# A change to a kernel

A Trainium2 kernel in raw Bass. Each change is traced through the code before it is run; then its result is given, and at the end why.

## The inputs

From the reference program:

~~~python
kernel_name = 'mk_gnn_resnorm_d2_gnn_r8_fb1a2a'
~~~

The reference program's inputs, by name, type and shape:

~~~text
x: float32 [12500, 128]
src: int32 [400000]
dst: int32 [400000]
edge_attr_64: float32 [400000, 64]
L0_gnn_W: float32 [128, 128]
L0_gnn_b: float32 [128]
L1_gnn_W: float32 [128, 128]
L1_gnn_att_src: float32 [128]
L1_gnn_att_dst: float32 [128]
L1_gnn_bias: float32 [128]
L1_gnn_We: float32 [64, 128]
L1_gnn_be: float32 [128]
~~~

## The kernel

This version passes the check below. Parts that the changes do not touch are left out, as marked.

~~~python
from contextlib import ExitStack
import concourse.bass as bass
from concourse import mybir
F32 = mybir.dt.float32
BF16 = mybir.dt.bfloat16
I32 = mybir.dt.int32
ALU = mybir.AluOpType
ACT = mybir.ActivationFunctionType
AX_X = mybir.AxisListType.X
P = 128
CHUNKS = 2
GE = CHUNKS * P
U = 8
# ... lines 14 to 16 left out
SLOPE = 0.2
# ... lines 18 to 24 left out
def after(eng, sem, count):
    if isinstance(count, int) and count <= 0:
        return
    eng.wait_ge(sem, count)
# ... lines 29 to 40 left out
def live(i, u, unroll, lag, total):
    return not isinstance(i, int) or 0 <= unroll * i + u - lag < total
def build(nc, x, src, dst, w0, b0, w1, att_src, att_dst, bias, out):
    N, D = x.shape
    E = src.shape[0]
    ET = E // P
    ETP = cdiv(ET, HT * HB) * HT * HB
    NB = cdiv(N, P)
    STEPS = cdiv(NB + 1, STEP)
    NC = STEPS * STEP
    NP = NC * P
    G = E // GE + NB
    G = cdiv(G, U) * U
# ... lines 54 to 62 left out
    def step_rows(t, s):
        return t[bass.ds(s * (STEP * P), STEP * P), :].rearrange("(q p) f -> p q f", p=P)
    def block_of(eng, g):
        return eng.value_load(group_block[0:1, BO + g:BO + g + 1], min_val=0, max_val=NB)
    def blocks_from(eng, engine, g, n):
        return nc.values_load_multi_w_load_instructions(
            group_block[0:1, bass.ds(BO + g, n)], engines=[engine], min_val=0, max_val=NB,
            skip_runtime_bounds_check_because="they are counts of at most NB ones")[1]
    with ExitStack() as ctx:
        def sb(name, shape, dt=F32, to=ctx):
            return to.enter_context(nc.sbuf_tensor(name, shape, dt))
        def psum(name, shape, dt=F32, to=ctx):
            return to.enter_context(nc.psum_tensor(name, shape, dt))
        def sem(name):
            return ctx.enter_context(nc.semaphore(name))
# ... lines 78 to 84 left out
        before = sb("before", [P, P])
# ... lines 86 to 90 left out
        group_block = sb("group_block", [1, BO + G], I32)
        group_edge = sb("group_edge", [1, G], I32)
        node3 = sb("node3", [P, NC, 3])
# ... lines 94 to 106 left out
        with ExitStack() as ph:
# ... lines 108 to 121 left out
            with nc.Block() as block:
# ... lines 123 to 153 left out
                def _(dve):
# ... lines 155 to 166 left out
                    nc.vector.tensor_scalar(before[:, :], earlier[:, :], TINY, 1.0, ALU.mult, ALU.add).then_inc(s_const, 1)
# ... lines 168 to 176 left out
                    dve.wait_ge(s_const, 12)
                    dve.wait_ge(s_split, 2)
                    def onehot(i, u):
                        b = HB * i + u
                        after(dve, s_counted, b - HB + 1)
                        for k, at, n in ((0, 0, P), (1, P, NB)):
                            last = nc.vector.tensor_tensor(
                                onehots[:, u, at:at + n, :], iota_rep[:, 0:n, :],
                                lohi[:, k, None, bass.ds(b * HT, HT)].broadcast_to([P, n, HT]), ALU.is_equal)
                        last.then_inc(s_onehot, 1)
                    ticks(dve, BATCHES, HB, 0, onehot)
                    high = ~(P - 1)
                    dve.wait_ge(s_load[1], 16)
                    nc.vector.tensor_scalar(bits[:, 1, :], dst_i[:, :], high, None, ALU.bitwise_and).then_inc(s_bits, 1)
                    nc.vector.tensor_scalar(bits[:, 2, :], src_i[:, :], high, None, ALU.bitwise_and).then_inc(s_bits, 1)
                    dve.wait_ge(s_bits, 4)
                    nc.vector.tensor_copy(parts[:, 0, :, 1], bits[:, 1, :]).then_inc(s_cast, 1)
                    nc.vector.tensor_copy(parts[:, 1, :, 1], bits[:, 0, :]).then_inc(s_cast, 1)
                    nc.vector.tensor_copy(parts[:, 0, :, 0], bits[:, 2, :]).then_inc(s_cast, 1)
                    dve.wait_ge(s_cast, 3)
                    nc.vector.tensor_scalar(bits[:, 0, :], src_i[:, :], P - 1, None, ALU.bitwise_and).then_inc(s_bits, 1)
                    dve.wait_ge(s_bits, 5)
                    nc.vector.tensor_copy(parts[:, 1, :, 0], bits[:, 0, :]).then_inc(s_cast, 1)
                    nc.vector.memset(pad_parts[:, 0, :, 0], float(N // P * P)).then_inc(s_cast, 1)
                    nc.vector.memset(pad_parts[:, 1, :, 0], float(N % P)).then_inc(s_cast, 1)
                    nc.vector.memset(pad_parts[:, 0, :, 1], float(2 * NP)).then_inc(s_cast, 1)
                    nc.vector.memset(pad_parts[:, 1, :, 1], 0.0).then_inc(s_cast, 1)
                    dve.wait_ge(s_counted, BATCHES)
                    nc.vector.tensor_copy(hist[:, 0:NB], ps_hist[:, :]).then_inc(s_hist, 1)
                @block.tensor
                def _(pe):
                    def count(i, u):
                        b = HB * i + u
                        pe.wait_ge(s_onehot, b + 1)
                        for j in range(HT):
                            last = nc.tensor.matmul(
                                ps_hist[:, :], onehots[:, u, 0:P, j], onehots[:, u, P:P + NB, j],
                                start=isinstance(i, int) and i == 0 and u == 0 and j == 0,
                                stop=isinstance(i, int) and b == BATCHES - 1 and j == HT - 1,
                                skip_group_check=True)
                        last.then_inc(s_counted, 1)
                    for t in range(HB):
                        count(0, t)
                    with pe.Fori(1, BATCHES // HB - 1) as i:
                        for u in range(HB):
                            count(i, u)
                    for u in range(HB):
                        count(BATCHES // HB - 1, u)
        s_w = sems("s_w_", 4)
        s_x = sems("s_x_", 2)
        s_xpad = sem("s_xpad")
        s_xt = sem("s_xt")
        s_xtc = sem("s_xtc")
        s_xw = sem("s_xw")
        s_xb = sem("s_xb")
        s_y = sem("s_y")
        s_deg = sem("s_deg")
        s_sqrt = sem("s_sqrt")
        s_dis = sem("s_dis")
        s_cnt = sem("s_cnt")
        s_ng = sem("s_ng")
        s_incl = sem("s_incl")
        s_past = sem("s_past")
        s_tab = sem("s_tab")
        s_tabc = sem("s_tabc")
# ... lines 242 to 248 stand in the diff
        with ExitStack() as ph:
            w0_sb = sb("w0_sb", [P, D], F32, ph)
            b0_bc = sb("b0_bc", [P, D], F32, ph)
            xs = sb("xs", [P, 2, STEP, D], F32, ph)
            xT = sb("xT", [P, 2, STEP * P], F32, ph)
            xb = sb("xb", [P, 2, STEP, D], F32, ph)
            root = sb("root", [P, NC], F32, ph)
            gi = sb("gi", [P, G], I32, ph)
            gf = sb("gf", [P, G], F32, ph)
            past = sb("past", [P, G], F32, ph)
            edge_base = sb("edge_base", [1, G], F32, ph)
            ng_i = sb("ng_i", [P, 2], I32, ph)
            ng = sb("ng", [P, 4], F32, ph)
            ps_xt = [psum(f"ps_xt{k}", [P, STEP * P], F32, ph) for k in range(2)]
            ps_xw = [psum(f"ps_xw{k}", [P, STEP, D], F32, ph) for k in range(2)]
            ps_cnt = psum("ps_cnt", [P, 2], F32, ph)
            ps_tab = psum("ps_tab", [P, GW], F32, ph)
            with nc.Block() as block:
                @block.gpsimd
                def _(pool):
                    nc.gpsimd.iota(gi[:, :], [[1, G]], base=0, channel_multiplier=0).then_inc(s_giota, 1)
                @block.sync
                def _(sp):
                    sp.dma_start(w0_sb[:, :], w0).then_inc(s_w[0], 16)
                    sp.dma_start(b0_bc[:, :], b0.rearrange("(o f) -> o f", o=1).broadcast_to([P, D])
                                 ).then_inc(s_w[1], 16)
                    def load(i, u):
                        s = 2 * i + u
                        after(sp, s_xt, s - 1)
                        if isinstance(i, int) and s == STEPS - 1:
                            sp.wait_ge(s_xpad, 1)
                            q = TAIL // P
                            if q:
                                sp.dma_start(xs[:, u, 0:q, :], x[N - TAIL:N - TAIL + q * P, :].rearrange(
                                    "(q p) f -> p q f", p=P)).then_inc(s_x[u], 16)
                            sp.dma_start(xs[0:TAIL - q * P, u, q, :], x[N - TAIL + q * P:N, :]).then_inc(s_x[u], 16)
                        else:
                            sp.dma_start(xs[:, u, :, :], step_rows(x, s)).then_inc(s_x[u], 16)
                    ticks(sp, STEPS, 2, 0, load)
                @block.tensor
                def _(pe):
                    pe.matmul(ps_cnt[0:NB, 0:1], hist[:, 0:NB], ones[:, 0:1], start=True, stop=True).then_inc(s_cnt, 1)
                    pe.wait_ge(s_ng, 3)
                    pe.matmul(ps_cnt[0:NB, 1:2], upto[0:NB, 0:NB], ng[0:NB, 1:2], start=True,
                              stop=True).then_inc(s_incl, 1)
                    pe.wait_ge(s_past, 1)
                    for c in range(GPARTS):
                        w = min(GW, G - c * GW)
                        for r, col in enumerate((ones[0:NB, 0:1], ng[0:NB, 2:3])):
                            after(pe, s_tabc, 2 * c + r)
                            pe.matmul(ps_tab[0:1, 0:w], col, past[0:NB, c * GW:c * GW + w], start=True,
                                      stop=True).then_inc(s_tab, 1)
                    def step(i, u):
                        s = 2 * i + u
                        if live(i, u, 2, 0, STEPS):
                            last = isinstance(i, int) and s == STEPS - 1
                            pe.wait_ge(s_x[u], 16 * (i + 1) + (16 if last and TAIL // P else 0))
                            after(pe, s_xtc, s - 1)
                            for q in range(STEP):
                                t = pe.transpose(ps_xt[u][:, q * P:(q + 1) * P], xs[:, u, q, :], ident[:, :])
                            t.then_inc(s_xt, 1)
                        if live(i, u, 2, 1, STEPS):
                            v = 1 - u
                            pe.wait_ge(s_xtc, s)
                            after(pe, s_xb, s - 2)
                            if isinstance(i, int) and s == 1:
# ... lines 315 to 321 left out
                def _(act):
                    act.wait_ge(s_deg, 1)
                    nc.scalar.activation(root[:, :], dis[:, :], ACT.Sqrt).then_inc(s_sqrt, 1)
                    def copy(i, u):
                        s = 2 * i + u
                        act.wait_ge(s_xt, s + 1)
                        after(act, s_xw, s - 1)
# ... lines 329 to 331 left out
                def _(dve):
# ... lines 333 to 343 left out
                    nc.vector.scalar_tensor_tensor(out=ng[0:NB, 2:3], in0=ng[0:NB, 1:2], scalar=-float(GE),
                                                   in1=ng[0:NB, 0:1], op0=ALU.mult, op1=ALU.add).then_inc(s_ng, 1)
# ... lines 346 to 353 left out
                    nc.vector.tensor_scalar(edge_base[0:1, :], gf[0:1, :], float(GE), None,
                                            ALU.mult).then_inc(s_past, 1)
                    dve.wait_ge(s_past, 2)
                    for c in range(GPARTS):
                        w = min(GW, G - c * GW)
# ... lines 359 to 371 left out
                    def scale(i, u):
# ... lines 373 to 377 left out
                        nc.vector.tensor_tensor(
                            y[:, bass.ds(s * (STEP * P), STEP * P)].rearrange("p (q f) -> p q f", f=D), xb[:, u, :, :],
                            dis[:, bass.ds(s * STEP, STEP)].unsqueeze(2).broadcast_to([P, STEP, D]),
                            ALU.mult).then_inc(s_y, 1)
# ... lines 382 to 404 left out
        s_msgc = sem("s_msgc")
        s_saved = sem("s_saved")
        s_scat = [sems(f"s_scat{v}_", CHUNKS) for v in range(4)]
        def copy_of(u, j):
            return (CHUNKS * u + j) % COPIES
        with ExitStack() as ph:
            rows = sb("rows", [2, U, GE, 2], BF16, ph)
            ones_bf = sb("ones_bf", [2, P], BF16, ph)
            cols = sb("cols", [P, U, 2 * CHUNKS], F32, ph)
            oh = sb("oh", [P, 2, CHUNKS, P], BF16, ph)
            same = sb("same", [P, 2, CHUNKS, P], BF16, ph)
            dup = sb("dup", [P, 2, CHUNKS], F32, ph)
            dup_i = sb("dup_i", [P, 2, CHUNKS], I32, ph)
            later = sb("later", [P, 2, CHUNKS], F32, ph)
            idx = sb("idx", [P, 4, CHUNKS], I32, ph)
            mix = sb("mix", [P, 2, CHUNKS * P], F32, ph)
            msg = sb("msg", [P, 4, CHUNKS, D], F32, ph)
            ps_bc = [psum(f"ps_bc{k}", [P, 512], F32, ph) for k in range(2)]
            ps_mix = [psum(f"ps_mix{k}", [P, CHUNKS * P], F32, ph) for k in range(2)]
            ps_msg = [psum(f"ps_msg{k}", [P, CHUNKS, D], F32, ph) for k in range(2)]
            with nc.Block() as block:
                @block.sync
                def _(sp):
                    def load(i, u):
                        g = U * i + u
                        first = sp.value_load(group_edge[0:1, bass.ds(g, 1)], min_val=0, max_val=E)
                        after(sp, s_bc, g - U + 1)
                        sp.dma_start(rows[:, u, :, :].rearrange("o e c -> o (e c)"),
                                     edges[:, bass.ds(first, GE), :].rearrange("o e c -> o (e c)")
                                     ).then_inc(s_row[u], 16)
                    ticks(sp, G, U, 0, load)
                @block.tensor
                def _(pe):
                    pe.wait_ge(s_ones, 1)
                    LB = 2
                    def tick(i, u, blocks=None):
                        t = U * i + u
                        if live(i, u, U, 0, G):
                            ps = ps_bc[u % 2]
                            after(pe, s_oh, t - 1)
                            pe.wait_ge(s_row[u], 16 * (i + 1))
                            for c in range(2):
                                for j in range(CHUNKS):
                                    k = GE + CHUNKS * c + j
                                    pe.matmul(ps[:, k:k + 1], rows[:, u, j * P:(j + 1) * P, c], ones_bf[:, 0:1],
                                              start=True, stop=True)
                            pe.matmul(ps[:, 0:GE], ones_bf[:, :], rows[:, u, :, 0], start=True,
                                      stop=True).then_inc(s_bc, 1)
                        if live(i, u, U, 1, G):
                            v = (u - 1) % 2
                            after(pe, s_mixc, t - 2)
                            pe.wait_ge(s_oh, t)
                            for j in range(CHUNKS):
                                m = pe.matmul(ps_mix[v][:, j * P:(j + 1) * P], oh[:, v, j, :], same[:, v, j, :],
                                              start=True, stop=True)
                            m.then_inc(s_mix, 1)
                        if live(i, u, U, LB, G):
                            v = u % 2
                            b = blocks[u] if blocks else block_of(pe, t - LB)
                            after(pe, s_msgc, t - 3)
                            pe.wait_ge(s_mixc, t - 1)
                            for j in range(CHUNKS):
                                m = pe.matmul(ps_msg[v][:, j, :], mix[:, v, j * P:(j + 1) * P],
                                              y[:, bass.ds(b * P, P)], start=True, stop=True)
                            m.then_inc(s_msg, 1)
# ... lines 470 to 476 stand in the diff
                        here, last = live(i, u, U, 0, G), live(i, u, U, 1, G)
                        v, w = u % 2, (u - 1) % 2
                        ps = ps_bc[v]
                        def matches(j):
                            nc.vector.scalar_tensor_tensor(
                                out=same[:, v, j, :], in0=ps[:, j * P:(j + 1) * P], scalar=cols[:, u, j:j + 1],
                                in1=before[:, :], op0=ALU.is_equal, op1=ALU.mult, accum_out=dup[:, v, j:j + 1])
                            return nc.vector.tensor_scalar(oh[:, v, j, :], iota_bf[:, :],
                                                           cols[:, u, CHUNKS + j:CHUNKS + j + 1], None, ALU.is_equal)
                        if here:
                            b = blocks[BO + u] if blocks else block_of(dve, t)
                            if u % 4 == 0:
                                after(dve, s_saved, 2 * i + u // 4 - 1)
                            dve.wait_ge(s_bc, t + 1)
                            nc.vector.tensor_copy(cols[:, u, 0:CHUNKS], ps[:, GE:GE + CHUNKS])
                            nc.vector.tensor_scalar(cols[:, u, CHUNKS:2 * CHUNKS], ps[:, GE + CHUNKS:GE + 2 * CHUNKS],
                                                    block_base[:, bass.ds(b, 1)], None, ALU.subtract).then_inc(s_cols, 1)
                        if last:
                            dve.wait_ge(s_oh, t)
                            nc.vector.tensor_copy(dup_i[:, w, :], dup[:, w, :]).then_inc(s_whole, 1)
                        if here:
                            after(dve, s_mix, t - 1)
                            dve.wait_ge(s_cols, t + 1)
                            matches(0)
                        if last:
                            dve.wait_ge(s_whole, t)
                            nc.vector.tensor_tensor(later[:, w, :], dup[:, w, :], dup_i[:, w, :],
                                                    ALU.not_equal).then_inc(s_later, 1)
                        if here:
                            for _ in range(1, CHUNKS):
                                m = matches(_)
                            m.then_inc(s_oh, 1)
                        if last:
                            v4 = (u - 1) % 4
                            for j in range(CHUNKS):
                                after(dve, s_scat[v4][j], 16 * uses(i, u, 5, 4))
                            dve.wait_ge(s_later, t)
                            nc.vector.scalar_tensor_tensor(out=idx[:, v4, :], in0=later[:, w, :], scalar=trash[:, 0:1],
                                                           in1=cols[:, (u - 1) % U, 0:CHUNKS], op0=ALU.mult,
                                                           op1=ALU.max).then_inc(s_idx, 1)
                    ticks(dve, G, U, 1, tick, lambda i: blocks_from(dve, mybir.EngineType.DVE, U * i - BO, U + BO))
                @block.scalar
                def _(act):
                    def tick(i, u):
                        t = U * i + u
                        if live(i, u, U, 0, G):
                            v = u % 2
                            after(act, s_msg, t - 1)
                            act.wait_ge(s_mix, t + 1)
                            nc.scalar.copy(mix[:, v, :], ps_mix[v][:, :]).then_inc(s_mixc, 1)
                            if u % 4 == 3:
                                act.wait_ge(s_cols, t + 1)
                                act.nop(nofuse=True)
                                nc.scalar.copy(edge_tab[:, bass.ds(4 * (t - 3), 16)],
                                               cols[:, u - 3:u + 1, :].rearrange("p s c -> p (s c)")
                                               ).then_inc(s_saved, 1)
                        if live(i, u, U, 1, G):
                            v, v4 = (u - 1) % 2, (u - 1) % 4
                            for j in range(CHUNKS):
                                after(act, s_scat[v4][j], 16 * uses(i, u, 5, 4))
                            act.wait_ge(s_msg, t)
                            nc.scalar.copy(msg[:, v4, :, :], ps_msg[v][:, :, :]).then_inc(s_msgc, 1)
                    ticks(act, G, U, 1, tick)
                @block.gpsimd
                def _(pool):
                    def tick(i, u):
# ... lines 543 to 545 left out
                        for j in range(CHUNKS):
                            after(pool, s_scat[(u - 2) % 4][j], 16 * uses(i, u, 2, 4))
                            pool.nop(nofuse=True)
                            pool.indirect_dma_start(
                                sums[copy_of(u, j)], bass.IndirectOffsetOnAxis(idx[:, u % 4, j:j + 1], 0),
                                msg[:, u % 4, j, :], None, compute_op=ALU.add).then_inc(s_scat[u % 4][j], 16)
                    ticks(pool, G, U, 0, tick)
                    for v in range(4):
                        for j in range(CHUNKS):
                            pool.wait_ge(s_scat[v][j], 16 * (G // 4))
# ... lines 556 to 576 left out
        with ExitStack() as ph:
# ... lines 578 to 594 left out
            with nc.Block() as block:
                @block.sync
                def _(sp):
# ... lines 598 to 600 left out
                    def load(i, u):
                        s = 2 * i + u
                        after(sp, s_res, 3 * (s - 1))
                        if isinstance(i, int) and s == STEPS - 1:
# ... lines 605 to 620 left out
                def _(act):
                    act.wait_ge(s_wt, 1)
                    nc.scalar.copy(w1t[:, :], ps_t[0][:, 0:D]).then_inc(s_wtc, 1)
                    def step(i, u):
# ... lines 625 to 628 left out
                        if live(i, u, 2, 1, STEPS):
                            v = 1 - u
                            act.wait_ge(s_x1t, s)
                            after(act, s_h, s - 2)
                            nc.scalar.copy(x1T[:, v, :], ps_t[v][:, :]).then_inc(s_x1tc, 1)
                            act.wait_ge(s_h, s)
                            if not isinstance(i, int) or s - 1 >= 2:
                                act.wait_ge(s_out1[v], 32 * (i if u else i - 1) if not isinstance(i, int)
                                            else 32 * ((s - 1) // 2))
                                after(act, s_hx1, s - 2)
# ... lines 639 to 647 left out
                def _(pe):
# ... lines 649 to 655 left out
                    def step(i, u):
                        s = 2 * i + u
                        if live(i, u, 2, 0, STEPS):
                            pe.wait_ge(s_x1n, STEP * (s + 1))
                            after(pe, s_x1tc, s - 1)
# ... lines 661 to 663 left out
                        if live(i, u, 2, 1, STEPS):
                            v = 1 - u
                            pe.wait_ge(s_x1tc, s)
                            after(pe, s_hxc, s - 2)
                            after(pe, s_node, 3 * (s - 2))
# ... lines 669 to 674 left out
                def _(dve):
# ... lines 676 to 679 left out
                    nc.vector.tensor_scalar(wcat[:, D:D + 2], ps_h[0][:, 0, 0:2], -1.0, None, ALU.mult).then_inc(s_wcat, 1)
                    def nodes(v, s):
                        dve.wait_ge(s_hxc, s + 1)
                        nc.vector.tensor_copy(node3[:, bass.ds(s * STEP, STEP), 2], hxs[:, v, :, D]).then_inc(s_node, 1)
                        nc.vector.tensor_copy(node3[:, bass.ds(s * STEP, STEP), 0], hxs[:, v, :, D + 1]).then_inc(s_node, 1)
                        dve.wait_ge(s_node, 3 * s + 2)
                        nc.vector.memset(hxs[:, v, :, D], 1.0).then_inc(s_hx1, 1)
                        dve.wait_ge(s_hx1, s + 1)
                        nc.vector.tensor_copy(
                            acc[:, bass.ds(s * (STEP * (P + 1)), STEP * (P + 1))].rearrange("p (q f) -> p q f", f=P + 1),
                            hxs[:, v, :, 0:D + 1]).then_inc(s_node, 1)
                    def step(i, u):
                        s = 2 * i + u
                        if live(i, u, 2, 0, STEPS):
                            tail = isinstance(i, int) and s == STEPS - 1
                            n = 1 + COPIES
                            dve.wait_ge(s_in[u], 16 * n * (i + 1) + (16 if tail and TAIL // P else 0))
                            r0, r1 = (res[:, u, k, :, :].rearrange("p q f -> p (q f)") for k in range(2))
                            r0q, r1q = (res[:, u, k, :, :] for k in range(2))
                            nc.vector.tensor_tensor(r0, cs[:, u, 0, :], cs[:, u, 1, :], ALU.add).then_inc(s_sum, 1)
                            nc.vector.tensor_tensor(r1, cs[:, u, 2, :], cs[:, u, 3, :], ALU.add).then_inc(s_sum, 1)
                            dve.wait_ge(s_sum, 3 * s + 2)
                            nc.vector.tensor_tensor(r0, r0, r1, ALU.add).then_inc(s_sum, 1)
                            dve.wait_ge(s_sum, 3 * s + 3)
                            nc.vector.tensor_tensor(r1, r0, y[:, bass.ds(s * (STEP * P), STEP * P)],
                                                    ALU.add).then_inc(s_res, 1)
                            dve.wait_ge(s_res, 3 * s + 1)
                            nc.vector.tensor_tensor(r0q, r1q, dis[:, bass.ds(s * STEP, STEP)].unsqueeze(2).broadcast_to(
                                [P, STEP, D]), ALU.mult).then_inc(s_res, 1)
                            dve.wait_ge(s_res, 3 * s + 2)
                            nc.vector.tensor_tensor(r1, r0, xs[:, u, :], ALU.add).then_inc(s_res, 1)
                            dve.wait_ge(s_res, 3 * s + 3)
                            for q in range(STEP):
                                nc.vector.bn_stats(stats[:, u, q, :], r1q[:, q, :]).then_inc(s_st, 1)
                            dve.wait_ge(s_st, STEP * (s + 1))
                            after(dve, s_ri, s - 1)
                            dve.nop(nofuse=True)
                            for q in range(STEP):
                                nc.vector.bn_aggr(mv[:, u, q, :], stats[:, u, q, :]).then_inc(s_ag, 1)
                            dve.wait_ge(s_rt, s + 1)
                            nc.vector.reciprocal(ri[:, u, :], rt[:, u, :]).then_inc(s_ri, 1)
                            dve.wait_ge(s_ri, s + 1)
                            if not isinstance(i, int) or s >= 2:
                                dve.wait_ge(s_out1[u], 32 * i)
                                after(dve, s_x1t, s - 1)
                            for q in range(STEP):
                                nc.vector.tensor_scalar(x1[:, u, q, :], r1q[:, q, :], mv[:, u, q, 0:1], ri[:, u, q:q + 1],
                                                        ALU.subtract, ALU.mult).then_inc(s_x1n, 1)
                        if live(i, u, 2, 1, STEPS):
                            nodes(1 - u, s - 1)
                    for t in range(2):
                        step(0, t)
                    with dve.Fori(1, (STEPS - 1) // 2) as i:
                        for u in range(2):
                            step(i, u)
                    nc.vector.memset(xs[:, (STEPS - 1) % 2, :], 0.0).then_inc(s_pad0, 1)
                    for t in range((STEPS - 1) // 2 * 2, STEPS + 1):
                        step(t // 2, t % 2)
                    dve.wait_ge(s_node, 3 * STEPS)
                    nc.vector.tensor_tensor(node3[:, :, 0], node3[:, :, 0], node3[:, :, 2], ALU.add).then_inc(s_node, 1)
                    dve.wait_ge(s_node, 3 * STEPS + 1)
                    nc.vector.scalar_tensor_tensor(out=node3[:, :, 1], in0=node3[:, :, 0], scalar=SLOPE,
                                                   in1=node3[:, :, 0], op0=ALU.mult, op1=ALU.min).then_inc(s_node, 1)
                    dve.wait_ge(s_node, 3 * STEPS + 2)
        yctx.close()
        s_ix = sem("s_ix")
        s_gath = sems("s_gath_", U)
# ... lines 747 to 753 stand in the diff
        s_shift = sem("s_shift")
        s_exp = sem("s_exp")
        s_we = sem("s_we")
        s_wec = sem("s_wec")
        s_agg = sem("s_agg")
        s_acc = sem("s_acc")
        with ExitStack() as ph:
            gidx = sb("gidx", [P, U, CHUNKS], I32, ph)
            dsts = sb("dsts", [P, U, CHUNKS], F32, ph)
            rows = sb("grows", [P, U, CHUNKS, HX], F32, ph)
            mask = sb("mask", [P, 4, CHUNKS, P], BF16, ph)
# ... lines 765 to 771 stand in the diff
            fade = sb("fade", [P, 4], F32, ph)
            we = sb("we", [P, 2, CHUNKS * P], F32, ph)
            ps_s = [psum(f"ps_s{k}", [P, CHUNKS * P], F32, ph) for k in range(4)]
            ps_w = [psum(f"ps_w{k}", [P, CHUNKS * P], F32, ph) for k in range(2)]
            ps_a = [psum(f"ps_a{k}", [P, P + 1], F32, ph) for k in range(2)]
            with nc.Block() as block:
                @block.gpsimd
                def _(pool):
                    def tick(i, u):
                        t = U * i + u
                        if u % 4 == 0:
                            pool.wait_ge(s_ix, 2 * i + u // 4 + 1)
                        after(pool, s_agg, t - U + 1)
                        pool.nop(nofuse=True)
                        for j in range(CHUNKS):
                            pool.indirect_dma_start(rows[:, u, j, :], None, hx,
                                                    bass.IndirectOffsetOnAxis(gidx[:, u, j:j + 1], 0)
                                                    ).then_inc(s_gath[u], 16)
                    ticks(pool, G, U, 0, tick)
                @block.scalar
                def _(act):
                    def tick(i, u):
                        t = U * i + u
                        if live(i, u, U, 0, G):
                            v = u % 2
                            after(act, s_sct, t - 1)
                            act.wait_ge(s_mask, t + 1)
                            act.wait_ge(s_gath[u], 16 * CHUNKS * (i + 1))
                            for j in range(CHUNKS):
                                a = nc.scalar.activation(sc[:, v, j, :], mask[:, u % 4, j, :], ACT.Identity,
                                                         bias=rows[:, u, j, D + 1:D + 2])
                            a.then_inc(s_sc, 1)
                        if live(i, u, U, 1, G):
                            v, w = (u - 1) % 2, (u - 1) % 4
                            after(act, s_we, t - 2)
                            after(act, s_acc, t - 4)
                            act.wait_ge(s_shift, t)
                            nc.scalar.activation(wt[:, v, :], lz[:, v, :], ACT.Exp, bias=new[:, v, 1:2], scale=-1.0)
                            nc.scalar.activation(fade[:, w:w + 1], drop[:, v, :], ACT.Exp).then_inc(s_exp, 1)
                        if live(i, u, U, 2, G):
                            v = u % 2
                            after(act, s_agg, t - 3)
                            act.wait_ge(s_we, t - 1)
                            nc.scalar.copy(we[:, v, :], ps_w[v][:, :]).then_inc(s_wec, 1)
                    ticks(act, G, U, 2, tick)
                @block.tensor
                def _(pe):
                    def tick(i, u):
                        t = U * i + u
                        if live(i, u, U, 0, G):
                            v = u % 2
                            after(pe, s_z, t - 3)
                            pe.wait_ge(s_sc, t + 1)
                            for j in range(CHUNKS):
                                m = pe.transpose(ps_s[u % 4][:, j * P:(j + 1) * P], sc[:, v, j, :], ident[:, :])
                            m.then_inc(s_sct, 1)
                        if live(i, u, U, 2, G):
                            v = u % 2
                            after(pe, s_wec, t - 3)
                            pe.wait_ge(s_exp, t - 1)
                            for j in range(CHUNKS):
                                m = pe.transpose(ps_w[v][:, j * P:(j + 1) * P], wt[:, v, j * P:(j + 1) * P],
                                                 ident[:, :])
                            m.then_inc(s_we, 1)
                        if live(i, u, U, 3, G):
                            v, w = (u - 3) % 2, (u - 3) % U
                            after(pe, s_acc, t - 4)
                            pe.wait_ge(s_wec, t - 2)
                            for j in range(CHUNKS):
                                m = pe.matmul(ps_a[v][:, :], we[:, v, j * P:(j + 1) * P], rows[:, w, j, 0:P + 1],
                                              start=(j == 0), stop=(j == CHUNKS - 1))
                            m.then_inc(s_agg, 1)
                    ticks(pe, G, U, 3, tick)
                @block.vector
                def _(dve):
                    LM, LA = 3, 6
                    def indices(g, at):
                        t4 = edge_tab[:, bass.ds(4 * g, 16)].rearrange("p (s c) -> p s c", c=2 * CHUNKS)
                        dve.nop(nofuse=True)
                        nc.vector.tensor_copy(gidx[:, at:at + 4, :], t4[:, :, 0:CHUNKS])
                        nc.vector.tensor_copy(dsts[:, at:at + 4, :], t4[:, :, CHUNKS:2 * CHUNKS]).then_inc(s_ix, 1)
                    def tick(i, u, blocks=None):
                        t = U * i + u
                        here, scored, summed = (live(i, u, U, lag, G) for lag in (0, LM, LA))
                        v, w = (u - LM) % 2, (u - LM) % 4
                        def masks(j):
                            return nc.vector.tensor_scalar(mask[:, u % 4, j, :], iota_bf[:, :], dsts[:, u, j:j + 1],
                                                           MASKED, ALU.not_equal, ALU.mult)
                        if here:
                            if u % 4 == 0:
                                dve.wait_ge(s_ix, 2 * i + u // 4 + 1)
                            after(dve, s_sc, t - 3)
                            masks(0)
# ... lines 865 to 889 stand in the diff
                                                           in1=ps_a[(u - LA) % 2][:, :],
                                                           op0=ALU.mult, op1=ALU.add).then_inc(s_acc, 1)
# ... lines 892 to 911 stand in the diff
        s_rd = sem("s_rd")
        s_xin = sems("s_xin_", 2)
        s_o = sem("s_o")
        s_os = sem("s_os")
        s_oa = sem("s_oa")
        s_ort = sem("s_ort")
        s_ori = sem("s_ori")
        s_on = sem("s_on")
        s_store = sems("s_store_", 2)
        with ExitStack() as ph:
            bias_bc = sb("bias_bc", [P, D], F32, ph)
            den = sb("den", [P, 2, NC], F32, ph)
            xs = sb("xs6", [P, 2, STEP, D], F32, ph)
            o = sb("o", [P, 2, 3, STEP, D], F32, ph)
            stats = sb("stats6", [P, 2, STEP, 6], F32, ph)
            mv = sb("mv6", [P, 2, STEP, 2], F32, ph)
            eps = sb("eps6", [P, 1], F32, ph)
            rt = sb("rt6", [P, 2, STEP], F32, ph)
            ri = sb("ri6", [P, 2, STEP], F32, ph)
            res = sb("res6", [P, 2, STEP, D], F32, ph)
            with nc.Block() as block:
                @block.sync
                def _(sp):
                    sp.dma_start(bias_bc[:, :], bias.rearrange("(o f) -> o f", o=1).broadcast_to([P, D])
                                 ).then_inc(s_bias, 16)
                    def load(i, u):
                        s = 2 * i + u
                        after(sp, s_o, 3 * (s - 1))
                        sp.dma_start(xs[:, u, :, :], step_rows(x1_dram, s)).then_inc(s_xin[u], 16)
                    ticks(sp, STEPS, 2, 0, load)
                @block.scalar
                def _(act):
                    def root(i, u):
                        s = 2 * i + u
                        act.wait_ge(s_oa, STEP * (s + 1))
                        nc.scalar.activation(rt[:, u, :], mv[:, u, :, 1], ACT.Sqrt, bias=eps[:, 0:1]).then_inc(s_ort, 1)
                        act.wait_ge(s_on, STEP * (s + 1))
                        if isinstance(i, int) and s == STEPS - 1:
                            q = TAIL // P
                            if q:
                                act.dma_start(out[N - TAIL:N - TAIL + q * P, :].rearrange("(q p) f -> p q f", p=P),
                                              res[:, u, 0:q, :]).then_inc(s_store[u], 16)
                            act.dma_start(out[N - TAIL + q * P:N, :], res[0:TAIL - q * P, u, q, :]
                                          ).then_inc(s_store[u], 16)
                        else:
                            act.dma_start(step_rows(out, s), res[:, u, :, :]).then_inc(s_store[u], 16)
                    ticks(act, STEPS, 2, 0, root)
                    act.wait_ge(s_store[1], 16 * (STEPS // 2))
                    act.wait_ge(s_store[0], 16 * cdiv(STEPS, 2) + (16 if TAIL // P else 0))
                @block.vector
                def _(dve):
                    nc.vector.memset(eps[:, :], EPS)
                    nc.vector.tensor_scalar(den[:, 0, :], acc[:, :].rearrange("p (b f) -> p b f", f=P + 1)[:, :, P],
                                            1e-16, None, ALU.add).then_inc(s_rd, 1)
                    dve.wait_ge(s_rd, 1)
                    nc.vector.reciprocal(den[:, 1, :], den[:, 0, :]).then_inc(s_rd, 1)
                    dve.wait_ge(s_rd, 2)
                    dve.wait_ge(s_bias, 16)
                    def step(i, u):
                        s = 2 * i + u
                        nc.vector.tensor_tensor(
                            o[:, u, 0, :, :],
                            acc[:, bass.ds(s * (STEP * (P + 1)), STEP * (P + 1))].rearrange(
                                "p (q f) -> p q f", f=P + 1)[:, :, 0:P],
                            den[:, 1, bass.ds(s * STEP, STEP)].unsqueeze(2).broadcast_to([P, STEP, D]),
                            ALU.mult).then_inc(s_o, 1)
# ... lines 978 to 987 left out
                        dve.nop(nofuse=True)
# ... lines 989 to 993 left out
                        if not isinstance(i, int) or s >= 2:
                            dve.wait_ge(s_store[u], 16 * i)
                        for q in range(STEP):
                            nc.vector.tensor_scalar(res[:, u, q, :], o[:, u, 2, q, :], mv[:, u, q, 0:1], ri[:, u, q:q + 1],
                                                    ALU.subtract, ALU.mult).then_inc(s_on, 1)
# ... lines 999 to 1014 left out
~~~

## The check

Each version is built for the chip and then run in the instruction-level simulator with its race detector on. The run must end, and the outputs must be finite and agree with the reference within bounds. A version can fail by a data race, a semaphore race, a deadlock, NaN or inf, wrong values, a read of memory that it has not written, or a refusal by the build. The simulator fills memory that was never written with NaN and refuses most reads of bytes that still belong to an earlier tile. The race detector takes semaphore waits and drains, with what follows from them, as order. Queue order serves between TensorE's matmuls and transposes, except in the row-tile case below; on another engine it does not order a compute instruction's write after an earlier compute instruction's read, whatever the distance. It also counts as data races, when nothing orders them, two engines on one PSUM bank and 32-partition quadrant, reads included; two matmuls from different row tiles of one tiling mode into one bank and quadrant; and two Pool instructions in which different Q7 cores both read or both write the same 16 partitions, the cores being counted from each operand's start partition. A wait on an engine's compute instruction covers its earlier compute instructions. Most reads of SBUF or PSUM bytes last written under another tensor's name are refused, padding included.

## Change 1, to the kernel above

~~~diff
--- before.py
+++ after.py
@@ -242,7 +242,7 @@
         s_giota = sem("s_giota")
         GW = 512
         GPARTS = cdiv(G, GW)
-        edge_tab = sb("edge_tab", [P, 4 * (G + 4)])
+        edge_tab = sb("edge_tab", [P, 4 * (G + U)])
         acc = sb("acc", [P, NC * (P + 1)])
         yctx = ExitStack()
         y = sb("y", [P, NC * P], F32, yctx)
@@ -470,7 +470,7 @@
                     ticks(pe, G, U, LB, tick, lambda i: blocks_from(pe, mybir.EngineType.PE, U * i - LB, U))
                 @block.vector
                 def _(dve):
-                    nc.vector.memset(edge_tab[:, 4 * G:4 * (G + 4)], 0.0)
+                    nc.vector.memset(edge_tab[:, 4 * G:4 * (G + U)], 0.0)
                     nc.vector.memset(ones_bf[:, :], 1.0).then_inc(s_ones, 1)
                     def tick(i, u, blocks=None):
                         t = U * i + u
@@ -747,7 +747,6 @@
         s_mask = sem("s_mask")
         s_sc = sem("s_sc")
         s_sct = sem("s_sct")
-        s_old = sem("s_old")
         s_z = sem("s_z")
         s_leaky = sem("s_leaky")
         s_new = sem("s_new")
@@ -765,7 +764,7 @@
             sc = sb("sc", [P, 2, CHUNKS, P], F32, ph)
             z = sb("z", [P, 2, CHUNKS * P], F32, ph)
             lz = sb("lz", [P, 2, CHUNKS * P], F32, ph)
-            old = sb("old", [P, 2, 3], F32, ph)
+            old_max = sb("old_max", [P, 2, 1], F32, ph)
             new = sb("new", [P, 2, 2], F32, ph)
             drop = sb("drop", [P, 2, 1], F32, ph)
             wt = sb("wt", [P, 2, CHUNKS * P], F32, ph)
@@ -865,25 +864,22 @@
                         if scored:
                             g = t - LM
                             b = blocks[LA - LM + u] if blocks else block_of(dve, g)
+                            old = node3[:, bass.ds(b, 1), :].rearrange("p o c -> p (o c)")
+                            after(dve, s_exp, g - 1)
+                            dve.wait_ge(s_sct, g + 1)
                             after(dve, s_new, g)
-                            if not isinstance(i, int):
-                                dve.nop(nofuse=True)
-                            nc.vector.tensor_copy(old[:, v, :], node3[:, bass.ds(b, 1), :].rearrange("p o c -> p (o c)")
-                                                  ).then_inc(s_old, 1)
                         if here:
                             masks(1).then_inc(s_mask, 1)
                         if scored:
-                            after(dve, s_exp, g - 1)
-                            dve.wait_ge(s_sct, g + 1)
-                            dve.wait_ge(s_old, g + 1)
-                            nc.vector.tensor_scalar(z[:, v, :], ps_s[w][:, :], old[:, v, 2:3], old[:, v, 0:1],
+                            nc.vector.tensor_copy(old_max[:, v, :], old[:, 1:2])
+                            nc.vector.tensor_scalar(z[:, v, :], ps_s[w][:, :], old[:, 2:3], old[:, 0:1],
                                                     ALU.add, ALU.min, accum_out=new[:, v, 0:1]).then_inc(s_z, 1)
                         if summed:
                             h = t - LA
                             w2 = (u - LA) % 4
                             c = blocks[u] if blocks else block_of(dve, h)
                             a = acc[:, bass.ds(c * (P + 1), P + 1)]
-                            if isinstance(i, int):
+                            if not scored:
                                 after(dve, s_acc, h)
                             dve.wait_ge(s_agg, h + 1)
                             nc.vector.scalar_tensor_tensor(out=a, in0=a, scalar=fade[:, w2:w2 + 1],
@@ -892,20 +888,21 @@
                         if scored:
                             dve.wait_ge(s_z, g + 1)
                             nc.vector.scalar_tensor_tensor(out=new[:, v, 1:2], in0=new[:, v, 0:1], scalar=SLOPE,
-                                                           in1=new[:, v, 0:1], op0=ALU.mult, op1=ALU.min)
-                            nc.vector.scalar_tensor_tensor(out=lz[:, v, :], in0=z[:, v, :], scalar=SLOPE,
-                                                           in1=z[:, v, :], op0=ALU.mult, op1=ALU.min
+                                                           in1=new[:, v, 0:1], op0=ALU.mult, op1=ALU.min
                                                            ).then_inc(s_leaky, 1)
                             dve.wait_ge(s_leaky, g + 1)
-                            nc.vector.tensor_tensor(drop[:, v, :], new[:, v, 1:2], old[:, v, 1:2],
+                            nc.vector.scalar_tensor_tensor(out=lz[:, v, :], in0=z[:, v, :], scalar=SLOPE,
+                                                           in1=z[:, v, :], op0=ALU.mult, op1=ALU.min)
+                            nc.vector.tensor_tensor(drop[:, v, :], new[:, v, 1:2], old_max[:, v, :],
                                                     ALU.subtract).then_inc(s_shift, 1)
                             nc.vector.tensor_copy(node3[:, bass.ds(b, 1), 0:2].rearrange("p o c -> p (o c)"),
                                                   new[:, v, :]).then_inc(s_new, 1)
-                        if here and u % 4 == 3 and not (isinstance(i, int) and t + 1 >= G):
-                            for k in range(4):
-                                after(dve, s_gath[(u + 1 + k) % U], 16 * CHUNKS * (i + (u + 1) // U))
-                            indices(t + 1, (u + 1) % U)
-                    indices(0, 0)
+                        if here and u % 4 == 3 and not (isinstance(i, int) and t + U - 3 >= G):
+                            for k in range(u - 3, u + 1):
+                                dve.wait_ge(s_gath[k], 16 * CHUNKS * (i + 1))
+                            indices(t + U - 3, u - 3)
+                    for g in range(0, U, 4):
+                        indices(g, g)
                     ticks(dve, G, U, LA, tick,
                           lambda i: blocks_from(dve, mybir.EngineType.DVE, U * i - LA, U + LA - LM))
         s_bias = sem("s_bias")
~~~

### Trace

1. The hunks.
- `edge_tab` grows from 4·(G+4) to 4·(G+8) columns; its tail memset follows.
- `s_old` goes; `old` [P,2,3] becomes `old_max` [P,2,1].
- Scored head: `old` is now a view of `node3` at block `b`; the waits on `s_exp`, `s_sct`, `s_new` stand before `masks(1)`; the nop and the copy go.
- New copy into `old_max`; the `z` op takes pointer scalars from `node3`.
- The `s_acc` wait is guarded by `not scored`, not `isinstance(i, int)`.
- `s_leaky` moves to the `new[:, v, 1:2]` op; `lz` follows that wait; `drop` reads `old_max`.
- `indices` refills slots `u-3..u` of `gidx` and `dsts` for groups t+5..t+8; two calls open the phase.

2. `edge_tab` bounds. With U = 8, `indices(g, at)` reads columns 4g..4g+15. At t = G-5 (u = 3) it reads groups G..G+3; at t = G-1 (u = 7), groups G+4..G+7, ending at column 4(G+8)-1, the last one. The memset covers 4G..4(G+8), so these bytes are written under that name. Growth is 64 bytes a partition.

3. `s_ix` counts. `indices(0,0)` gives 1, `indices(4,4)` gives 2. t = 3 fills slots 0..3 with groups 8..11 (3); t = 7 fills 4..7 with 12..15 (4); t = 11 gives 5. Readers wait `2 * i + u // 4 + 1`: t = 0 needs 1, t = 4 needs 2, t = 8 needs 3, t = 12 needs 4. The last, t = G-4, needs G/4, issued at t = G-9, where t+5 = G-4 < G. Counts and slots agree.

4. Can the refill overwrite `gidx` under a gather? `dve.wait_ge(s_gath[k], 16 * CHUNKS * (i + 1))` for k = u-3..u waits 32(i+1): both gathers of that slot in this trip. Deadlock? The gather of tick t needs `s_agg >= t-7`, whose chain needs `s_shift` of group t-8, issued at DVE tick t-5. It is earlier, so nothing circles. Could a further increment meet the wait? Trip i+1 gathers wait on the `s_ix` that this refill raises, so they come later.

5. Can the refill overwrite `dsts` under `masks`? Both are VectorE, where the check takes no queue order for a write after a read. At tick t (u = 3) `masks(0)` and `masks(1)` read `dsts[:, 3, j]`, and `indices` writes `dsts[:, 0:4, :]` in the same tick. A wait must cover `masks(1)` of tick t or something later.
 - Scored tick: `dve.wait_ge(s_z, g + 1)` waits on the `z` op issued after `masks(1)`, and covers the earlier instructions. The first refill is at t = 3 = LM, so g = 0 is live and `s_z >= 1` is waited.
 - Every refill tick has 3 ≤ t ≤ G-1, so 0 ≤ t-3 < G and `scored` holds. The hazard is ordered at each one.
 The refilled data is read after `dve.wait_ge(s_ix, ...)` at u % 4 == 0, which covers both copies.

6. `node3` reads. Group g-1 writes `node3[:, b, 0:2]` and raises `s_new` to g. `after(dve, s_new, g)` precedes both the `old_max` copy and the `z` op, also when two groups share a block. The write of group g comes after `s_z >= g+1`, which covers both reads. Column 2 is written in the earlier phase only.

7. `old_max`. Written by the copy, read by `drop` after `s_z >= g+1`; the copy is issued before the `z` op, so it is covered. The rewrite of slot v at group g against `drop` of g-2: `s_new >= g` covers the `node3` copy of group g-1 and all VectorE instructions before it. Value: column 1 before the update, as `old[:, v, 1:2]` held.

8. `z`, `new`, `lz`, `drop`.
 - `z[:, v]` at g against the `lz` read at g-2: `s_new >= g` covers it.
 - `new[:, v]` is ScalarE's bias for group g-2; `after(dve, s_exp, g - 1)` is that group's increment, on the second Exp, covering the first. It still precedes the writes of `new`, `lz` and `drop`.
 - `new[:, v, 1:2]` raises `s_leaky`; the wait precedes `drop` and the `node3` copy.
 - `lz` has no increment of its own, but `drop` follows it and raises `s_shift`, which `act.wait_ge(s_shift, t)` takes.
 - `ps_s[w]`: `s_sct >= g+1` precedes the read; TensorE reuses the bank after `s_z >= t-3`, the read of group t-4.

9. Moving the waits above `masks(1)`: a cycle? At tick t they concern groups t-3 and t-5. `s_sct >= t-2` needs `s_sc >= t-2`, needing `s_mask >= t-2`, raised at tick t-3. ScalarE reaches its tick t-3 after `s_shift >= t-4` (tick t-2 of VectorE). `s_exp >= t-4` comes in ScalarE tick t-4. TensorE tick t-3 follows its tick t-4, needing `s_exp >= t-5` and `s_acc >= t-8` (h = t-9, VectorE tick t-3). All lie behind the present tick.

10. The `s_acc` guard. Groups h-1 and h may share block c, so the update of `a` at tick t must follow that of tick t-1. In a scored tick: tick t-1 issued the `acc` op, then the `node3` copy raising `s_new` to g; tick t waits `s_new >= g` with g = t-3 ≥ 3. Tick t-1 is scored too, so the order holds. Ticks G+3..G+5 are not scored, and `after(dve, s_acc, h)` stands there with h = G-3..G-1, all reachable.

11. Operands. The `z` op has one tensor input from PSUM, an SBUF output, an accumulator output and two fp32 [P,1] pointer scalars. The Trainium skill, in "DVE: scalar operands, raw-bit mode, write accounting and state across instructions", requires two pointer scalars to share a dtype; they do. Both now sit at a register-held offset. The scatter phase uses one such scalar, `block_base[:, bass.ds(b, 1)]`, which shows the form for one and does not settle it for two with `accum_out`; the Trainium skill does not say. This stays open.

12. The removed nop. It stood after the `s_new` wait in loop ticks only. Now three waits stand before `masks(1)`, and after the `s_sc` wait comes `masks(0)`. Order does not depend on the nop, since each wait precedes its user on the same queue. Whether the builder limits waits or registers per instruction is left open here; three waits followed by the kept nop occur in `indices`, now four `s_gath` waits as before. The verdict does not rest on this.

13. Weighing. Counts, slots, bounds and values agree, and each same-engine hazard has a wait. The riskiest new access is the `dsts` refill over slots read in the same tick, closed by `dve.wait_ge(s_z, g + 1)`; next is the shared-block `acc` update, closed by `after(dve, s_new, g)`. What remains possible is a build refusal of steps 11 and 12. The forecast is a pass.

Verdict before the run: it passes the check (chance of passing: 77 in 100).

### Result

The version passed the check.

## Why change 1 passed

A near version failed with a data race:

~~~text
RaceCondition: Single-core race (core 0)
WRITE(node3) without proper synchronization with prior op READ(node3) which is DVE instruction #17242, but this WRITE is only synchronized with DVE instructions through #17240.
Prior Instruction I-3512 : DVE TensorTensor out=[dt.float32@drop_set:[[2, 128], [1, 1]]] in=[dt.float32@new_set+1:[[4, 128], [1, 1]], dt.float32@node3_set:R[DVE_tmp_3517][[300, 128], [1, 1]]] op=AluOpType.subtract  update:S[s_shift]++1
Current Instruction I-3519 : DVE TensorCopy out=[dt.float32@node3_set:R[DVE_tmp_3506][[300, 128], [1, 2]]] in=[dt.float32@new_set:[[4, 128], [1, 2]]]  update:S[s_new]++1
~~~

From that version to this one:

~~~diff
--- before.py
+++ after.py
@@ -765,4 +765,5 @@
             z = sb("z", [P, 2, CHUNKS * P], F32, ph)
             lz = sb("lz", [P, 2, CHUNKS * P], F32, ph)
+            old_max = sb("old_max", [P, 2, 1], F32, ph)
             new = sb("new", [P, 2, 2], F32, ph)
             drop = sb("drop", [P, 2, 1], F32, ph)
@@ -871,4 +872,5 @@
                             masks(1).then_inc(s_mask, 1)
                         if scored:
+                            nc.vector.tensor_copy(old_max[:, v, :], old[:, 1:2])
                             nc.vector.tensor_scalar(z[:, v, :], ps_s[w][:, :], old[:, 2:3], old[:, 0:1],
                                                     ALU.add, ALU.min, accum_out=new[:, v, 0:1]).then_inc(s_z, 1)
@@ -892,5 +894,5 @@
                             nc.vector.scalar_tensor_tensor(out=lz[:, v, :], in0=z[:, v, :], scalar=SLOPE,
                                                            in1=z[:, v, :], op0=ALU.mult, op1=ALU.min)
-                            nc.vector.tensor_tensor(drop[:, v, :], new[:, v, 1:2], old[:, 1:2],
+                            nc.vector.tensor_tensor(drop[:, v, :], new[:, v, 1:2], old_max[:, v, :],
                                                     ALU.subtract).then_inc(s_shift, 1)
                             nc.vector.tensor_copy(node3[:, bass.ds(b, 1), 0:2].rearrange("p o c -> p (o c)"),
~~~

The weak place is the running value in column 1 of `node3`, kept with `ALU.min` and staged in `old_max`. The change makes `old` a view of `node3`, and each scored tick later writes `node3[:, bass.ds(b, 1), 0:2]`. The check's stated rule decides the case: on VectorE, queue order does not order a write after an earlier read, while a wait on a compute instruction covers that engine's earlier compute instructions.

In the near version `drop` read `old[:, 1:2]` directly, and the `node3` copy followed with no wait between. The message names this pair: I-3512, the subtract raising `s_shift`, and I-3519, the copy raising `s_new`. The write was synchronized through #17240, likely the op raising `s_leaky`; the read was #17242, likely just after `lz`.

Here `nc.vector.tensor_copy(old_max[:, v, :], old[:, 1:2])` is issued before the `z` op, and `drop` reads `old_max`. Both reads of `node3` then fall under `dve.wait_ge(s_z, g + 1)`, which precedes the write and `drop`. Before the change, the copy into `old` and the `s_old` wait gave this protection.

The Trainium skill's "VectorE: DVE Perf Modes" measures stale same-engine reads after writes, not writes after reads. Whether the near version would harm a chip is not run.

The trace in hindsight. Steps 6 and 7 decided it: the `node3` write follows `s_z >= g+1`, "which covers both reads", and `drop` reads `old_max`. Step 13 ranked the `dsts` refill and the `acc` update as riskiest and omitted this access, where the near version failed.

Step 12 miscounts: "three waits followed by the kept nop occur in `indices`". There are four, on `s_gath[k]` for k = u-3..u, as the same sentence then says, and they stand before the call of `indices`, not in it. Step 9 says that the moved waits concern groups t-3 and t-5; the `s_new` wait, which already stood before `masks(1)`, concerns group t-4, whose increment is issued at tick t-1, so its conclusion stands.

Step 12 left a possible builder limit open, and step 11 left the builder's behaviour open. The result settles both for the build and simulator: two register-offset pointer scalars with `accum_out` are accepted, as is removing the nop. The chip is not run.

To carry over. When a staging copy is replaced by a direct view of a tensor that the same VectorE tick later overwrites, list every read of that view and check that each is issued no later than a compute instruction whose semaphore is waited on ahead of the write, or has an explicit drain between it and the write.
